# A change to a kernel

A Trainium2 kernel in Tile. Each change is traced through the code before it is run; then its result is given, and at the end why.

## The inputs

The reference program's inputs, by name, type and shape:

~~~text
x: float32 [3125, 256]
src: int32 [103125]
dst: int32 [103125]
edge_attr_16: float32 [103125, 16]
edge_attr_4: float32 [103125, 4]
L0_gnn_Wp: float32 [256, 256]
L0_gnn_a_src: float32 [1, 8, 32]
L0_gnn_a_trg: float32 [1, 8, 32]
L0_gnn_Wskip: float32 [256, 256]
L0_gnn_bias: float32 [256]
L0_mix_Wqkv: float32 [256, 768]
L0_mix_Wproj: float32 [256, 256]
L0_mix_bproj: float32 [256]
L0_mix_ln_g: float32 [256]
L0_mix_ln_b: float32 [256]
L0_mix_Wg1: float32 [256, 64]
L0_mix_bg1: float32 [64]
L0_mix_Wg2: float32 [64, 256]
L0_mix_bg2: float32 [256]
L0_ffn_gamma: float32 [256]
L0_ffn_beta: float32 [256]
L0_ffn_Wr: float32 [256, 8]
L0_ffn_br: float32 [8]
L0_ffn_W1: float32 [8, 256, 512]
L0_ffn_b1: float32 [8, 512]
L0_ffn_W2: float32 [8, 512, 256]
L0_ffn_b2: float32 [8, 256]
L1_gnn_W1: float32 [4, 64, 256]
L1_gnn_a1: float32 [4, 128]
L1_gnn_W2: float32 [256, 256]
L1_gnn_a2: float32 [512]
L1_mix_Wq: float32 [256, 256]
L1_mix_Wk: float32 [256, 256]
L1_mix_Wv: float32 [256, 256]
L1_mix_Wm: float32 [256, 256]
L1_mix_W1: float32 [512, 512]
L1_mix_W2: float32 [512, 256]
L1_mix_g1: float32 [256]
L1_mix_b1: float32 [256]
L1_mix_g2: float32 [256]
L1_mix_b2: float32 [256]
L1_ffn_sW1: float32 [256, 256]
L1_ffn_sb1: float32 [256]
L1_ffn_sW2: float32 [256, 128]
L1_ffn_sb2: float32 [128]
L1_ffn_sW3: float32 [128, 256]
L1_ffn_sb3: float32 [256]
L1_ffn_eW1: float32 [4, 256, 128]
L1_ffn_eb1: float32 [4, 128]
L1_ffn_eW2: float32 [4, 128, 64]
L1_ffn_eb2: float32 [4, 64]
L1_ffn_eW3: float32 [4, 64, 256]
L1_ffn_eb3: float32 [4, 256]
L1_ffn_gW: float32 [256, 4]
L1_ffn_gb: float32 [4]
L2_gnn_W: float32 [256, 256]
L2_gnn_att_src: float32 [4, 64]
L2_gnn_att_dst: float32 [4, 64]
L2_gnn_bias: float32 [256]
L2_gnn_gamma: float32 [256]
L2_gnn_beta: float32 [256]
L2_mix_Wq: float32 [256, 256]
L2_mix_Wkv: float32 [512, 256]
L2_mix_Wproj: float32 [256, 256]
L2_mix_bproj: float32 [256]
L2_ffn_Wr: float32 [256, 8]
L2_ffn_br: float32 [8]
L2_ffn_W1: float32 [8, 256, 256]
L2_ffn_b1: float32 [8, 256]
L2_ffn_g1: float32 [8, 256]
L2_ffn_be1: float32 [8, 256]
L2_ffn_m1: float32 [8, 256]
L2_ffn_v1: float32 [8, 256]
L2_ffn_W2: float32 [8, 256, 256]
L2_ffn_b2: float32 [8, 256]
L2_ffn_g2: float32 [8, 256]
L2_ffn_be2: float32 [8, 256]
L2_ffn_m2: float32 [8, 256]
L2_ffn_v2: float32 [8, 256]
L2_ffn_Wo: float32 [8, 256, 256]
L2_ffn_bo: float32 [8, 256]
L3_gnn_W_n: float32 [256, 256]
L3_gnn_attn_l: float32 [8, 32, 4]
L3_gnn_attn_r: float32 [8, 32, 4]
L3_gnn_attn_m: float32 [8, 16, 4]
L3_mix_kln_weight: float32 [8, 1, 32]
L3_mix_kln_bias: float32 [8, 1, 32]
L3_mix_vln_weight: float32 [8, 1, 32]
L3_mix_vln_bias: float32 [8, 1, 32]
L3_ffn_W1: float32 [256, 1024]
L3_ffn_b1: float32 [1024]
L3_ffn_Wg: float32 [1024, 8]
L3_ffn_bg: float32 [8]
L3_ffn_Wd: float32 [8, 1024, 256]
L3_ffn_bd: float32 [8, 256]
~~~

## The kernel

This version passes the check below. Parts that the changes do not touch are left out, as marked.

~~~python
from contextlib import ExitStack
from types import SimpleNamespace
import numpy as np
import concourse.bacc as bacc
import concourse.bass as bass
import concourse.tile as tile
from concourse import mybir
from concourse.bass_utils import run_bass_kernel_spmd
F32 = mybir.dt.float32
BF16 = mybir.dt.bfloat16
I32 = mybir.dt.int32
I16 = mybir.dt.int16
U8 = mybir.dt.uint8
AF = mybir.ActivationFunctionType
OP = mybir.AluOpType
AX = mybir.AxisListType
PSUM = bass.MemoryType.PSUM
DRAM = bass.MemoryType.DRAM
P = 128
N = 3125
TP = 125
NT = N // TP
C = 256
KC = C // P
NE = 806
EP = P * NE
CH = 13
# ... lines 28 to 32 left out
NS = -(-N // P)
GN = 5
NG = N // GN
# ... lines 36 to 40 left out
SC = 8
NE2 = 808
MARGIN = 4
HID = 1024
ENDS = [(0, 3), (3, 3), (6, 3), (9, 3), (12, 3), (15, 3), (18, 3), (21, 2), (23, 2)]
# ... lines 46 to 52 stand in the diff
    return bass.AP(tensor=ap.tensor, offset=ap.offset + offset, ap=[list(d) for d in dims])
class Net:
    def __init__(self, ctx, tc, ins):
        self.tc, self.nc, self.ins = tc, tc.nc, ins
# ... lines 57 to 59 left out
        self.dram = ctx.enter_context(tc.tile_pool(name="dram", bufs=1, space=DRAM))
        self.norms = ctx.enter_context(tc.tile_pool(name="norms", bufs=7))
# ... lines 62 to 64 left out
        self.ident = c.tile([P, P], F32, name="ident")
        nc.vector.tensor_scalar(self.ident, d, 0.0, None, op0=OP.is_equal)
# ... lines 67 to 74 left out
        self.ones = c.tile([P, P], F32, name="ones")
        nc.vector.memset(self.ones, 1.0)
        self.eps5 = c.tile([P, 1], F32, name="eps5")
        nc.vector.memset(self.eps5, 1e-5)
    def sort_edges(self):
        nc, tc, ins = self.nc, self.tc, self.ins
        self.rec = self.dram.tile([EP, ER], F32, name="rec")
        self.cnt_d = self.dram.tile([2, HI * P], F32, name="cnt_d")
        with ExitStack() as s:
# ... lines 84 to 135 left out
            for k in range(NCH):
                cs = slice(k * CH, (k + 1) * CH)
                row = w.tile([P, CH * P], I32, name="row")
# ... lines 139 to 190 left out
        self.same = c.tile([P, NE], F32, name="same")
# ... lines 192 to 255 left out
        for i, (t0, nt) in enumerate(groups):
# ... lines 257 to 268 left out
    def weight(self, pool, name, rows=C):
        w = self.ins[name]
        t = pool.tile([min(rows, P), max(rows // P, 1), w.shape[-1]], F32, name="w_" + name)
        self.nc.sync.dma_start(t, w.rearrange("(k p) f -> p k f", p=min(rows, P)))
        return t
# ... lines 274 to 287 left out
    def gnn_nodes(self, name, xT, H, EC):
        nc, tc = self.nc, self.tc
        D = C // H
        HW = H * (D + 1)
# ... lines 292 to 330 left out
    def gnn_edges(self, name, H, EC, slope, masked=False):
        nc, tc = self.nc, self.tc
        D = C // H
        HW = H * (D + 1)
        W = HW + EC
        sums = self.dram.tile([EP, HW + H], F32, name="sums_" + name, tag="sums")
# ... lines 337 to 430 left out
    def gnn_gather(self, att, sums, carry, H, eps=None, loop_slope=None):
        nc, tc = self.nc, self.tc
        D = C // H
        HW = H * (D + 1)
# ... lines 435 to 527 left out
    def row(self, pool, name, parts=TP):
        v = self.ins[name]
        n = v.shape[-1]
        t = pool.tile([parts, n], F32, name="r_" + name)
        self.nc.scalar.dma_start(t, dview(v, 0, [[0, parts], [1, n]]))
        return t
    def experts(self, pool, name, E, rows, queues=None):
# ... lines 535 to 540 left out
    def layernorm(self, out, src, group=None):
# ... lines 542 to 545 left out
        t0, nt = group
# ... lines 547 to 554 left out
        t0, nt = group
# ... lines 556 to 564 left out
        t0, nt = group
# ... lines 566 to 576 left out
    def first_max(self, pool, v, tag):
        nc = self.nc
        _, n, E = v.shape
# ... lines 580 to 584 left out
        one = pool.tile([TP, n, E], F32, name="one_" + tag)
        nc.vector.tensor_tensor(one, v, mx[:, :, None].to_broadcast([TP, n, E]), OP.is_equal)
        nc.vector.tensor_mul(one, one, back_b)
        at = pool.tile([TP, n], F32, name="at_" + tag)
# ... lines 589 to 591 left out
    def top2(self, pool, v):
        nc = self.nc
        _, n, E = v.shape
# ... lines 595 to 611 left out
    def exponents(self, pool, v):
        nc = self.nc
        _, n, E = v.shape
# ... lines 615 to 620 left out
    def shares(self, pool, p):
        nc = self.nc
        _, n, E = p.shape
# ... lines 624 to 630 left out
        E = w.shape[-1]
# ... lines 632 to 638 left out
    def add_weighted_biases(self, pool, psum, x, wf, b):
        nc = self.nc
        _, n, E = wf.shape
# ... lines 642 to 649 left out
    def mm(self, p, pairs):
        for i, (a, b) in enumerate(pairs):
            self.nc.tensor.matmul(p, a, b, start=(i == 0), stop=(i == len(pairs) - 1))
# ... lines 653 to 660 left out
    def mix0(self, x, xn, xT):
        nc, tc = self.nc, self.tc
        with ExitStack() as s:
# ... lines 664 to 673 left out
            bproj = self.row(c, "L0_mix_bproj", parts=1)
            gate = c.tile([P, KC, N], F32, name="gate")
# ... lines 676 to 693 left out
            with tc.tile_pool(name="m0k", bufs=1) as kp:
# ... lines 695 to 709 left out
                for t in range(NT):
                    ts = slice(t * TP, (t + 1) * TP)
                    p = ps.tile([TP, C], F32, name="p_tr")
                    for m in range(KC):
                        nc.tensor.transpose(p[:, m * P:(m + 1) * P], kT[:, m, ts], self.ident)
# ... lines 715 to 719 left out
                    nc.scalar.activation(v, p, AF.Copy)
                    for m in range(KC):
                        ms = slice(m * P, (m + 1) * P)
# ... lines 723 to 726 left out
            for t0, nt in GROUPS:
                n = nt * TP
                cs = slice(t0 * TP, t0 * TP + n)
                og = w.tile([P, KC, 512], F32, name="og")
                for m in range(KC):
# ... lines 732 to 734 left out
                    nc.scalar.activation(q[:, :n], p[:, :n], AF.Copy)
                    p = ps.tile([P, 512], F32, name="p_tr")
                    nc.tensor.matmul(p[:, :n], ctxt[:, m, :], q[:, :n], start=True, stop=True)
                    nc.vector.tensor_mul(og[:, m, :n], p[:, :n], gate[:, m, cs])
                for t in range(nt):
                    p = ps.tile([TP, C], F32, name="p_a")
                    self.mm(p, [(og[:, m, t * TP:(t + 1) * TP], wproj[:, m, :]) for m in range(KC)]
# ... lines 742 to 754 stand in the diff
            nc.vector.scalar_tensor_tensor(x[:, t, :], r, -1.0, x[:, t, :], op0=OP.add, op1=OP.add)
    def ffn0_weights(self, c):
        nc = self.nc
        E = 8
        w1 = self.experts(c, "L0_ffn_W1", E, C)
        w2 = self.experts(c, "L0_ffn_W2", E, 512)
        b1 = self.vecs(c, "L0_ffn_b1", E, 512)
        b2 = c.tile([E, C], F32, name="b2")
        nc.sync.dma_start(b2, self.ins["L0_ffn_b2"])
        wr = self.weight(c, "L0_ffn_Wr")
        br = self.row(c, "L0_ffn_br")
        g, b = self.vec(c, "L0_ffn_gamma"), self.vec(c, "L0_ffn_beta")
        return w1, w2, b1, b2, wr, br, g, b
    def ffn0(self, x, xn, xT, weights):
        nc, tc = self.nc, self.tc
        E, F = 8, 4
        with ExitStack() as s:
# ... lines 772 to 774 left out
            w1, w2, b1, b2, wr, br, g, b = weights
# ... lines 776 to 778 left out
            wf = self.top2(c, self.scores(c, ps, xT, NT, wr, br))
            self.add_weighted_biases(w, ps, x, wf, b2)
            for t0, nt in GROUPS:
                n = nt * TP
                cs = slice(t0 * TP, t0 * TP + n)
# ... lines 784 to 794 left out
    def keys_values(self, c, w, x, xn, xT, wkv, work, add=lambda i: None):
# ... lines 796 to 847 left out
    def mix1(self, x, xn, xT, work=iter(()), results=None):
        nc, tc = self.nc, self.tc
        with ExitStack() as s:
# ... lines 851 to 855 left out
            wkv = c.tile([P, KC, 2 * C], F32, name="wkv")
# ... lines 857 to 865 left out
            g1, b1 = self.vec(c, "L1_mix_g1"), self.vec(c, "L1_mix_b1")
# ... lines 867 to 922 left out
    def elu(self, w, att, t0=0, nt=NT):
# ... lines 924 to 929 left out
        E = 4
# ... lines 931 to 951 left out
        E = 4
# ... lines 953 to 1016 left out
    def gnn2_out(self, x, xn, att, weights, t0=0, nt=NT):
# ... lines 1018 to 1034 left out
    def mix2(self, x, xn, xT, work=iter(())):
# ... lines 1036 to 1064 left out
        E = 8
# ... lines 1066 to 1070 left out
        nc.scalar.activation(var, var, AF.Sqrt, bias=eps, scale=1.0)
# ... lines 1072 to 1079 left out
        E = 8
        wr, br = self.weight(c, "L2_ffn_Wr"), self.row(c, "L2_ffn_br")
# ... lines 1082 to 1091 left out
        t0, nt = GROUPS[0]
        self.layernorm(xn, x, GROUPS[0])
        for k in range(KC):
            p = ps.tile([P, 4, TP], F32, name="p_o")
# ... lines 1096 to 1098 left out
    def ffn2(self, x, xn, xT, weights, tail=None, between=None):
        nc, tc = self.nc, self.tc
        E = 8
# ... lines 1102 to 1193 left out
        for t0, nt in GROUPS:
# ... lines 1195 to 1240 left out
        for t0 in range(0, NT, 2):
# ... lines 1242 to 1248 left out
    def ffn3_weights(self, c):
        nc = self.nc
        E, F = 8, 8
# ... lines 1252 to 1255 left out
        b1 = self.vec(c, "L3_ffn_b1", rows=1024)
# ... lines 1257 to 1260 left out
    def ffn3(self, x, xn, xT, weights, out):
        nc, tc = self.nc, self.tc
        E, F = 8, 8
        with ExitStack() as s:
            w = s.enter_context(tc.tile_pool(name="f3w", bufs=2))
            ps = s.enter_context(tc.tile_pool(name="f3p", bufs=2, space=PSUM))
            wd, w1, b1, wg, bg, bd = weights
            self.layernorm(xn, x)
            self.transposed(ps, xT, xn)
            for t0, nt in GROUPS:
# ... lines 1271 to 1278 left out
                _, one = self.first_max(w, prob, "1")
# ... lines 1280 to 1295 left out
    def attend(self, name, xT, H, EC, slope, masked=False):
        self.gnn_nodes(name, xT, H, EC)
        return self.gnn_edges(name, H, EC, slope, masked)
class Dense(Net):
    def prepare(self, pool, xT):
        nc, tc, ins = self.nc, self.tc, self.ins
        self.seg_d = self.dram.tile([2, TP, GN, SEG], F32, name="seg_d")
        self.ok = pool.tile([1, 1], I32, name="ok")
        with ExitStack() as s:
# ... lines 1305 to 1315 left out
            at = w.tile([TP, GN], F32, name="at")
# ... lines 1317 to 1328 left out
            def edges():
# ... lines 1330 to 1353 left out
                more = w.tile([TP, 1], F32, name="more")
# ... lines 1355 to 1359 left out
                for t in range(NT):
                    c0, c1 = self.columns(t)
                    nc.gpsimd.memset(under[:, c0:self.columns(t + 1)[0] if t < NT - 1 else NE], float((t + 1) * TP))
                    nc.gpsimd.memset(above[:, self.columns(t - 1)[1] if t else 0:c1], float(t * TP))
                nc.vector.tensor_tensor(above, dst, above, OP.is_ge)
                nc.vector.tensor_tensor(under, dst, under, OP.is_lt)
                nc.vector.tensor_mul(above, above, under)
                nc.vector.tensor_reduce(found[:, 1:2], above, AX.X, OP.add)
# ... lines 1368 to 1374 stand in the diff
                group = yield
            p_f = ps.tile([1, 2], F32, name="p_e")
            nc.tensor.matmul(p_f, self.ones[:, 0:1], found, start=True, stop=True)
# ... lines 1378 to 1380 left out
            for i, op in enumerate((OP.max, OP.min)):
# ... lines 1382 to 1384 left out
            for i, op in enumerate((OP.max, OP.min)):
                nc.tensor.transpose(p[:, i, :], ends[:, i, :], self.ident[:TP, :TP])
                nc.vector.tensor_reduce(both[:, i:i + 1], p[:, i, :], AX.X, op)
            edge = w.tile([1, 2], F32, name="edge")
            for i, op in enumerate((OP.max, OP.min)):
                p = ps.tile([1, 16], F32, name="p_e")
                nc.tensor.transpose(p, both[:, i:i + 1], self.ident[:16, :16])
# ... lines 1392 to 1399 left out
            self.mm(p_w, [(self.ones[:, 0:1], wk[:, k, :]) for k in range(KC)])
# ... lines 1401 to 1409 left out
    def begin(self, pool, x, xn, xT):
        nc, tc = self.nc, self.tc
        self.ctx_d = self.dram.tile([P, KC * (P + 1)], F32, name="ctx_d")
        with ExitStack() as s:
            c = s.enter_context(tc.tile_pool(name="c0", bufs=1))
# ... lines 1415 to 1418 left out
            wkv = self.keys_weight(c)
# ... lines 1420 to 1424 left out
            for i, (t0, nt) in enumerate(GROUPS):
# ... lines 1426 to 1429 left out
                if i < BEFORE:
                    for t in range(t0, t0 + nt):
                        self.context_tile(w, ps, p_ctx, xT, wkv, t)
            self.context_bank(w, p_ctx, False)
            part = c.tile([P, KC, P + 1], F32, name="ctx_part")
            nc.scalar.activation(part, p_ctx, AF.Copy)
            nc.sync.dma_start(self.ctx_d, part.rearrange("p m f -> p (m f)"))
            next(checks, None)
    def keys_weight(self, c, name="w_kv"):
        wkv = c.tile([P, KC, 2 * C], F32, name=name)
        self.nc.gpsimd.dma_start(wkv, self.ins["L0_mix_Wqkv"][:, C:].rearrange("(k p) f -> p k f", p=P))
        return wkv
    def context_tile(self, w, ps, p_ctx, xT, wkv, t):
        nc = self.nc
        p = ps.tile([P, 2 * C], F32, name="p_a")[:TP]
        self.mm(p, [(xT[:, k, t * TP:(t + 1) * TP], wkv[:, k, :]) for k in range(KC)])
# ... lines 1446 to 1449 left out
        nc.scalar.activation(v[:, :, :P], p[:, C:].rearrange("p (m f) -> p m f", m=KC), AF.Copy)
        nc.gpsimd.memset(v[:, :, P], 1.0)
        for m in range(KC):
            nc.tensor.matmul(p_ctx[:, m, :], ek[:, m * P:(m + 1) * P], v[:, m, :], start=False, stop=False)
    def context_bank(self, w, p_ctx, start):
        nc = self.nc
# ... lines 1456 to 1465 stand in the diff
            self.context_bank(w, p_ctx, True)
            for t in range(4 * BEFORE, NT):
                self.context_tile(w, ps, p_ctx, xT, wkv, t)
                yield
            self.context_bank(w, p_ctx, False)
            ctx = w.tile([P, KC, 512], F32, name="xnnT")[:, :, :P + 1]
            nc.sync.dma_start(ctx, self.ctx_d.rearrange("p (m f) -> p m f", m=KC))
            nc.vector.tensor_add(ctx, ctx, p_ctx)
        inv = c.tile([P, KC], F32, name="inv")
        nc.vector.reciprocal(inv, ctx[:, :, P])
        for m in range(KC):
            nc.vector.scalar_tensor_tensor(ctx[:, m, :P], ctx[:, m, :P], inv[:, m:m + 1], self.heads, op0=OP.mult, op1=OP.mult)
        yield
        for k in range(KC):
            p = ps.tile([P, 512], F32, name="p_a")
            for m in range(KC):
                nc.tensor.transpose(p[:, m * P:(m + 1) * P], wq[:, k, m * P:(m + 1) * P], self.ident)
            wt = w.tile([P, C], F32, name="wq_t")
            nc.vector.tensor_copy(wt, p[:, :C])
            p = ps.tile([P, 512], F32, name="p_a")
            for m in range(KC):
                nc.tensor.matmul(p[:, m * P:(m + 1) * P], wt[:, m * P:(m + 1) * P], ctx[:, m, :P], start=True, stop=True)
            nc.vector.tensor_copy(fold[:, k, :], p[:, :C])
            yield
    def columns(self, t):
# ... lines 1491 to 1497 stand in the diff
            c = s.enter_context(tc.tile_pool(name="cnt", bufs=1))
            w = s.enter_context(tc.tile_pool(name="cntw", bufs=2))
            wo = s.enter_context(tc.tile_pool(name="cnto", bufs=1))
            wf = s.enter_context(tc.tile_pool(name="cntf", bufs=1))
# ... lines 1502 to 1508 left out
            for i, name in enumerate(("lo_t", "key_t")):
                R = 2 if i else 1
                t = c.tile([P, NG, 2, R], BF16, name=name)
                for b in range(GN):
                    p = ps.tile([P, 4, KEYS], F32, name="p_cnt")
                    for j in range(2):
                        nc.tensor.transpose(p[:, j, :TP], seg[i][:, b, j * P:(j + 1) * P], self.ident[:TP, :TP])
                    for r in range(R):
                        nc.scalar.activation(t[:, b * TP:(b + 1) * TP, :, r], p[:, :2, :TP].rearrange("p i g -> p g i"), AF.Copy)
# ... lines 1518 to 1526 left out
            stage = None
            done, steps = 0, -(-NG // B)
            order = [g0 for k in BLOCKS for g0 in range(k * 50, min(k * 50 + 50, NG), B)]
            for step, g0 in enumerate(order):
                n = min(B, NG - g0)
                m = 2 * n
                lo = lo_t[:, g0:g0 + n].rearrange("p g i r -> p (g i r)")
                key = key_t[:, g0:g0 + n].rearrange("p g i r -> p (g i) r")
# ... lines 1535 to 1540 left out
                at = g0 * GN % 250
                if at == 0:
                    stage = w.tile([P, NS, 250], U8, name="stage")
                    far = wf.tile([P, NS, 250], BF16, name="far") if g0 * GN // 250 in FAR else None
                for u in range(0, n, 4):
# ... lines 1546 to 1551 left out
                    o = stage[:, :, at + u * GN:at + (u + m) * GN]
                    nc.scalar.activation(o.rearrange("p t (g d) -> p t g d", d=GN),
                                         p[:, :m, :].rearrange("p g (t d) -> p t g d", d=GN), AF.Copy)
                    if far is not None:
                        nc.scalar.activation(far[:, :, at + u * GN:at + (u + m) * GN].rearrange("p t (g d) -> p t g d", d=GN),
# ... lines 1557 to 1563 stand in the diff
                while done < (step + 1) * PIECES0 // steps:
                    next(work, None)
                    done += 1
            for _ in work:
                pass
    def mix0_pieces(self, x, xn, xT, nodes, c, w):
# ... lines 1570 to 1588 stand in the diff
                xnn = xn[:, t0:t0 + nt, :]
                self.layernorm(xn, xn, (t0, nt))
                yield
                xnnT = w.tile([P, KC, 512], F32, name="xnnT")
                for k in range(KC):
                    p = ps.tile([P, 512], F32, name="p_a")
                    for t in range(nt):
                        nc.tensor.transpose(p[:, t * TP:(t + 1) * TP], xnn[:, t, k * P:(k + 1) * P], self.ident[:TP, :TP])
                    nc.scalar.activation(xnnT[:, k, :n], p[:, :n], AF.Identity, bias=b[:, k:k + 1], scale=g[:, k:k + 1])
# ... lines 1598 to 1601 left out
                nc.scalar.activation(hg[:, :n], p[:64, :n], AF.Gelu, bias=bg1[:, 0:1], scale=1.0)
                yield
                gate = w.tile([P, KC, 512], F32, name="gate")
                for m in range(KC):
                    p = ps.tile([P, 512], F32, name="p_a")
                    self.mm(p[:, :n], [(wg2[:, 0, m * P:(m + 1) * P], hg[:, :n])])
                    nc.scalar.activation(gate[:, m, :n], p[:, :n], AF.Sigmoid, bias=bg2[:, m:m + 1], scale=1.0)
                yield
                for m in range(KC):
                    p = ps.tile([P, 512], F32, name="p_a")
                    self.mm(p[:, :n], [(fold[:, k, m * P:(m + 1) * P], xT[:, k, cs]) for k in range(KC)])
                    nc.vector.tensor_mul(gate[:, m, :n], p[:, :n], gate[:, m, :n])
                yield
                for t in range(0, nt, 2):
                    p = ps.tile([TP, 2, C], F32, name="p_a")
                    for i in range(min(2, nt - t)):
                        self.mm(p[:, i, :], [(gate[:, m, (t + i) * TP:(t + i + 1) * TP], wproj[:, m, :]) for m in range(KC)])
# ... lines 1619 to 1621 left out
    def nodes(self, c, name, H):
        HW = C + H
        return (c.tile([P, NS, HW + 31], F32, name="zs"), c.tile([P, NS, H], F32, name="bar"),
                self.dram.tile([H, N], F32, name="q_" + name))
    def logs(self, c, name, H):
        return c.tile([P, 2, NS, H], F32, name="log_s"), self.dram.tile([H, N], F32, name="log_" + name)
    def node_pieces(self, nodes, name, xT, H, slope, w, ps, logs=None):
        nc = self.nc
        zs, bar, q_d = nodes
        D = C // H
        HW = H * (D + 1)
        gw = self.gnn_weight(w, ps, name, H, "p_a")
        es = w.tile([P, NS, H], F32, name="es")
        nc.gpsimd.memset(es[:, NS - 1, :], 0.0)
        nc.gpsimd.memset(zs[:, NS - 1, :], 0.0)
        nc.gpsimd.memset(zs[:, :, HW:], 0.0)
        yield GROUPS[0][1]
        at = 0
        for t0, nt in GROUPS:
            cs = slice(t0 * TP, (t0 + nt) * TP)
            p = ps.tile([P, 512], F32, name="p_a")[:H, :nt * TP]
            self.mm(p, [(gw[:, k, C + H:], xT[:, k, cs]) for k in range(KC)])
            q = w.tile([64, 512], F32, name="hg")[:H, :nt * TP]
            nc.scalar.activation(q, p, AF.Exp, scale=1.0 - slope)
            nc.sync.dma_start(q_d[:, cs], q)
            if logs:
                e = w.tile([P, KC, 512], F32, name="gate")[:H, 0, :nt * TP]
                nc.scalar.activation(e, p, AF.Copy)
                nc.sync.dma_start(logs[1][:, cs], e)
            yield t0 + nt
            while at < NS and min((at + 1) * P, N) <= (t0 + nt) * TP:
                t, at = at, at + 1
                n = min(P, N - t * P)
                p = ps.tile([P, 512], F32, name="p_a")[:, :C + H]
                self.mm(p[:n], [(xT[:, k, t * P:t * P + n], gw[:, k, :C + H]) for k in range(KC)])
                zh = zs[:n, t, :HW].rearrange("p (h d) -> p h d", h=H)
                nc.scalar.activation(zh[:, :, :D], p[:n, :C].rearrange("p (h d) -> p h d", h=H), AF.Copy)
                nc.vector.tensor_copy(es[:n, t, :], p[:n, C:])
                yield t0 + nt + (4 if at < NS and min((at + 1) * P, N) > (t0 + nt) * TP else 0)
        nc.scalar.activation(bar, es, AF.Exp, scale=slope - 1.0)
        if logs:
            nc.gpsimd.tensor_copy(logs[0][:, 0], es)
            nc.gpsimd.tensor_scalar(logs[0][:, 1], es, slope - 1.0, None, op0=OP.mult)
        nc.scalar.activation(es, es, AF.Exp)
        nc.vector.tensor_scalar(es, es, 2.0 ** -30, None, op0=OP.mult)
        yield
        for h in range(H):
            zh = zs[:, :, h * (D + 1):(h + 1) * (D + 1)]
            nc.vector.tensor_mul(zh[:, :, :D], zh[:, :, :D], es[:, :, h:h + 1].to_broadcast([P, NS, D]))
            nc.vector.tensor_copy(zh[:, :, D], es[:, :, h])
            if h % 2:
                yield
    def dense_nodes(self, c, name, xT, H, slope):
        nodes = self.nodes(c, name, H)
        with self.tc.tile_pool(name="dn", bufs=1) as w, self.tc.tile_pool(name="dnp", bufs=4, space=PSUM) as ps:
            for _ in self.node_pieces(nodes, name, xT, H, slope, w, ps):
                pass
        return nodes
    def beside(self, c, name, xT, H, slope, mix):
        nodes = self.nodes(c, name, H)
        with self.tc.tile_pool(name="dn", bufs=1) as w, self.tc.tile_pool(name="dnp", bufs=1, space=PSUM) as ps:
            work = self.node_pieces(nodes, name, xT, H, slope, w, ps)
            mix(work)
            for _ in work:
                pass
        return nodes
    def weigh(self, w, q, bar, a, n, K, width=875):
        pt = w.tile([P, width], F32, name="pt")
        self.nc.vector.scalar_tensor_tensor(pt[:K, :n], q, bar, a[:K, :n], op0=OP.max, op1=OP.mult)
        return pt
    def count_tile(self, w, t, d0, n, loops, width=875):
# ... lines 1693 to 1705 stand in the diff
        zs, bar, q_d, log_s, log_d = nodes
        ENGINES = {mybir.EngineType.PE, mybir.EngineType.DVE, mybir.EngineType.Activation, mybir.EngineType.Pool, mybir.EngineType.SP}
        with ExitStack() as s:
            def room(name, bufs, **kw):
# ... lines 1710 to 1728 left out
            def turned(o, k, wait, write):
                for _ in range(wait):
                    yield
                p = ps_t.tile([P, 4, P], F32, name="p_o")[:TP]
                for j in range(k):
                    nc.tensor.transpose(p[:, j, :], o[:, j * TP:(j + 1) * TP], self.ident)
# ... lines 1735 to 1751 left out
            def near_counts(n):
                c, _ = near[n // NS]
                counts[n] = self.count_tile(wa, n % NS, c * TP, nq, False, nq)
            def near_weigh(n):
                u, t = divmod(n, NS)
                h = near[u][1]
                a, K = counts.pop(n)
# ... lines 1759 to 1765 left out
            def near_sums(n):
                u, t = divmod(n, NS)
                c, h = near[u]
                K = min(P, N - t * P)
# ... lines 1770 to 1785 left out
            def far_counts(m):
                t = m % NS
                K = min(P, N - t * P)
                fars[m] = wa.tile([P, nr], BF16, name="a_far", bufs=3)
                nc.sync.dma_start(fars[m][:K], self.far_d[t, :K, :])
            def far_weigh(m):
                u, t = divmod(m, NS)
                K = min(P, N - t * P)
# ... lines 1794 to 1803 left out
            def far_sums(m):
                u, t = divmod(m, NS)
                K = min(P, N - t * P)
# ... lines 1807 to 1810 left out
                for b in range(3):
                    for i in range(2):
                        z = (2 * u + i) * W
                        nc.tensor.matmul(far_accs[u][b][64 * i:64 * i + 64, :n], zs[:K, t, z:z + 64], fs[i][:K, b * n:(b + 1) * n],
                                         start=(t == 0), stop=(t == NS - 1))
                if t == NS - 1:
                    for b, acc in enumerate(far_accs.pop(u)):
                        c = f0 + 3 * b
                        turns.append(turned(evict(acc, n), 3, 4 if b == 0 else 0,
                                            att[:, c:c + 3, 2 * u * D:(2 * u + 2) * D].rearrange("p t (j d) -> p t j d", d=D)))
                    if 2 * u + 2 == H:
                        ends.append(then(we, ps_e, f0, nf))
            near = [(c, h) for c in (n0, n0 + nn) for h in range(H)]
            NN, NF = len(near) * NS, H // 2 * NS
            qs, counts, pts, here, accs, logs, fars, far_pts, far_accs = ({} for _ in range(9))
            with tc.manual_schedule(engines=ENGINES):
# ... lines 1827 to 1835 left out
                for n in range(NN + 1):
                    if n < NN:
                        u, t = divmod(n, NS)
                        near_weigh(n)
                        if n + 4 < NN:
# ... lines 1841 to 1847 stand in the diff
                                far_counts(m + 2)
                            v, k = divmod(m, NS)
                            if k == NS - 1 and v + 1 < H // 2:
                                for i in range(2):
# ... lines 1852 to 1857 stand in the diff
                    piece(n % 3 and m <= NF)
                while turns:
                    piece()
                in_loop.close()
                banks.append(room("dapl", 7, space=PSUM))
                ends.append(then(we, ps_e, n0 + nn, nn))
                while ends:
                    ends = [e for e in ends if next(e, self) is not self]
    def dense(self, att, nodes, then, loops=False, early=None):
# ... lines 1867 to 1869 left out
        zs, bar, q_d = nodes
        with ExitStack() as s:
            wq = s.enter_context(tc.tile_pool(name="daq", bufs=6))
            wa = s.enter_context(tc.tile_pool(name="daa", bufs=4))
            wp = s.enter_context(tc.tile_pool(name="dap", bufs=7))
            wo = s.enter_context(tc.tile_pool(name="dao", bufs=1))
# ... lines 1876 to 1878 left out
            for t0, nt in ((0, 6), (6, 6), (12, 6), (18, 7)):
                d0, n = t0 * TP, nt * TP
# ... lines 1881 to 1883 left out
                for i in range(4):
                    qs.append(wq.tile([P, 875], F32, name="q_head"))
                    nc.scalar.dma_start(qs[i][:, :n], dview(q_d, i * N + d0, [[0, P], [1, n]]))
                acc = [ps1.tile([P, 2, 512], F32, name=f"acc{i}") for i in range(3)]
                with tc.manual_schedule(engines={mybir.EngineType.PE}):
                    for t in range(NS):
                        a, K = self.count_tile(wa, t, d0, n, loops)
# ... lines 1891 to 1915 left out
                    p = ps.tile([TP, 3, P], F32, name="p_o")
# ... lines 1917 to 1930 left out
    def dense_one(self, x, name, xT, slope):
        nc, tc = self.nc, self.tc
        with ExitStack() as s:
# ... lines 1934 to 1937 left out
            wa = s.enter_context(tc.tile_pool(name="daa", bufs=4))
            wp = s.enter_context(tc.tile_pool(name="dap", bufs=6))
            wo = s.enter_context(tc.tile_pool(name="dao", bufs=4))
            ps = s.enter_context(tc.tile_pool(name="dapp", bufs=2, space=PSUM))
            for t0, nt in GROUPS:
                d0, n = t0 * TP, nt * TP
                acc = [ps.tile([TP, C + 1], F32, name=f"acc{i}") for i in range(nt)]
                for t in range(NS):
                    a, K = self.count_tile(wa, t, d0, n, False)
# ... lines 1947 to 1956 left out
    def edge_weights(self, c):
        nc, ins = self.nc, self.ins
# ... lines 1959 to 1966 left out
        with ExitStack() as s:
# ... lines 1968 to 1974 left out
            row = w.tile([P, NE2], I32, name="dst_in")
# ... lines 1976 to 1980 left out
    def edge_attention(self, x, xT, weights, pieces, then):
        nc, tc, ins = self.nc, self.tc, self.ins
        H, D, EC = 8, 32, 32
        HW = H * (D + 1)
# ... lines 1985 to 2027 left out
                rows[i] = w.tile([TP, SC * P], I16, name="row", bufs=4)
# ... lines 2029 to 2138 left out
    def route(self, c, one, nj):
        nc, tc = self.nc, self.tc
        _, T, E = one.shape
# ... lines 2142 to 2170 left out
            steps = w.tile([TP, NT], F32, name="steps")
# ... lines 2172 to 2235 left out
    def route3_weights(self, c):
        w1 = self.weight(c, "L3_ffn_W1")
        b1 = self.vec(c, "L3_ffn_b1", rows=1024)
        return w1, b1, self.weight(c, "L3_ffn_Wg", rows=1024), self.row(c, "L3_ffn_bg")
    def room3(self, xT):
        a, b = xT.rearrange("p k n -> p (k n)"), self.xn_all.rearrange("p t c -> p (t c)")
        Q = 8 * C
        parts = [a[:, i * Q:(i + 1) * Q] for i in range(3)] + [b[:, i * Q:(i + 1) * Q] for i in range(2)]
# ... lines 2244 to 2254 left out
    def hidden3(self, w, ps, x, room, t0, nt, weights, ones, hid_d):
        nc = self.nc
        E, F = 8, 8
        w1, b1, wg, bg = weights
        n = nt * TP
        _, xn, xT = room
# ... lines 2261 to 2296 left out
        _, one = self.first_max(w, prob, "1")
# ... lines 2298 to 2303 left out
        for t in range(nt):
            for i in range(2):
# ... lines 2306 to 2308 left out
                row = w.tile([P, 513], F32, name="hid_row", bufs=4)[:TP]
# ... lines 2310 to 2314 left out
    def routed3(self, ones, hid_d, parts, out):
        nc, tc = self.nc, self.tc
        E, F = 8, 8
        NJ = (N + E * (P - 1)) // P
        y_d = self.dram.tile([N + NJ * P, C], F32, name="y_d")
        with ExitStack() as s:
# ... lines 2321 to 2331 left out
            def rows(j):
# ... lines 2333 to 2336 left out
                for i in range(2):
# ... lines 2338 to 2342 left out
                    else:
                        nc.scalar.activation(hts[j][:, :4, :], p, AF.Copy)
# ... lines 2345 to 2358 left out
            for i, q in enumerate((nc.sync, nc.scalar)):
# ... lines 2360 to 2362 left out
    def matrix_rows(self, pool, name, queue=None):
        E, n = self.ins[name].shape
        t = pool.tile([P, E * n], F32, name="m_" + name)
        (queue or self.nc.scalar).dma_start(t, dview(self.ins[name], 0, [[0, P], [1, E * n]]))
        return t
    def gate0_weights(self, c, hold):
        E = 8
        return (self.weight(c, "L0_ffn_Wr"), self.row(c, "L0_ffn_br"), self.vec(c, "L0_ffn_gamma"), self.vec(c, "L0_ffn_beta"),
                c.tile([TP, 2, NT, E], BF16, name="one_e"), hold.tile([TP, 2, NT], F32, name="share"))
# ... lines 2372 to 2378 stand in the diff
        ys, es = {}, {}
        for k in range(nt + 3):
# ... lines 2381 to 2387 stand in the diff
                nc.vector.tensor_add(x[:, t, :], x[:, t, :], xn[:, t, :])
                st = self.norms.tile([TP, nc.vector.BN_STATS_DIM], F32, name="bn_st")
                nc.vector.bn_stats(st, x[:, t, :])
                nc.vector.bn_aggr(mv[:, k - 3, :], st)
            yield k < nt
            if k < nt:
                t = t0 + k
                nc.vector.tensor_add(xn[:, t, :], xn[:, t, :], ys.pop(k))
# ... lines 2396 to 2402 left out
        nc.scalar.activation(rstd[:, :nt], mv[:, :nt, 1], AF.Sqrt, bias=self.eps10[:TP], scale=1.0 + 1e-5)
        yield
        nc.vector.reciprocal(rstd[:, :nt], rstd[:, :nt])
# ... lines 2406 to 2411 stand in the diff
                t = t0 + k
                nc.scalar.activation(xn[:, t, :], x[:, t, :], AF.Identity, bias=off[:, k:k + 1], scale=rstd[:, k:k + 1])
            self.part_dma(nc.sync, xn_d.rearrange("(p t) f -> p t f", p=TP)[:, t0 + a:t0 + a + na, :], xn[:, t0 + a:t0 + a + na, :])
            yield
            for k in range(KC):
                p = ps.tile([P, 512], F32, name="p_o")
                for t in range(na):
                    nc.tensor.transpose(p[:, t * TP:(t + 1) * TP], xn[:, t0 + a + t, k * P:(k + 1) * P], self.ident[:TP, :TP])
# ... lines 2420 to 2428 stand in the diff
        tops = []
        for i in range(2):
            m, one = self.first_max(w, v, "12"[i])
            tops.append(m)
            nc.vector.tensor_copy(ones[:, i, ts, :], one)
            yield
# ... lines 2435 to 2445 left out
    def routed0_weights(self, c):
        nc, ins = self.nc, self.ins
        E = 8
        w1 = c.tile([P, KC, 2, E, C], F32, name="w1_0")
        w2 = c.tile([P, 4, E, C], F32, name="w2_0")
        b1 = c.tile([P, 2, E, C], F32, name="b1_0")
# ... lines 2452 to 2454 left out
        for i in range(2):
            nc.sync.dma_start(b1[:, i], dview(ins["L0_ffn_b1"], i * C, [[0, P], [2 * C, E], [1, C]]))
        for e in range(E):
            nc.sync.dma_start(w2[:, :, e, :], ins["L0_ffn_W2"][e].rearrange("(k p) f -> p k f", p=P))
        return w1, w2, b1, self.matrix_rows(c, "L0_ffn_b2", nc.sync)
    def routed0(self, x, xn, xT, xn_d, gate, weights):
        nc, tc = self.nc, self.tc
        E = 8
        NJ = (2 * N + E * (P - 1)) // P
        y_d = self.dram.tile([2 * N + NJ * P, C], F32, name="y0_d")
        _, _, g, b, ones, share = gate
        w1, w2, b1, b2 = weights
        with ExitStack() as s:
# ... lines 2468 to 2506 left out
            steps = ((0, fetch), (2, lambda j: rows(j, 0)), (3, first), (2, lambda j: rows(j, 1)), (4, turn), (5, second))
            with tc.manual_schedule(engines={mybir.EngineType.PE, mybir.EngineType.DVE}):
                for j in range(NJ + 5):
                    for back, step in steps:
                        if 0 <= j - back < NJ:
                            step(j - back)
        return y_d
    def results0(self, pool, y_d, share, x, xn):
        nc = self.nc
        landed = {}
        def load(i):
            t0, nt = GROUPS[i]
            landed[i] = xn[:, t0:t0 + nt, :], pool.tile([TP, 4, C], F32, name="y_in")[:, :nt, :]
            for r, y in enumerate(landed[i]):
                own = y_d[r * N:(r + 1) * N, :].rearrange("(p t) f -> p t f", p=TP)
                self.part_dma(nc.gpsimd if r else nc.sync, y, own[:, t0:t0 + nt, :])
        def add(i):
            t0, nt = GROUPS[i]
            for r, y in enumerate(landed[i]):
# ... lines 2526 to 2529 left out
    def scatter(self, y_d, to, j, y, group):
        st = self.nc.gpsimd.indirect_dma_start(out=y_d, out_offset=bass.IndirectOffsetOnAxis(ap=to[:, j:j + 1], axis=0),
                                               in_=y, in_offset=None)
        self.tc.declare_no_dep(st.ins, group=group, reason="each place has a row of its own")
        self.tc.add_to_no_dep_group(group, st.ins)
    def run(self, x_in, out):
        nc, tc = self.nc, self.tc
        self.setup_dense()
        pool = self.ctx.enter_context(tc.tile_pool(name="x", bufs=1))
        x = pool.tile([TP, NT, C], F32, name="x")
        self.xn_all = pool.tile([P, NT, C], F32, name="xn")
# ... lines 2541 to 2547 stand in the diff
        ok = nc.values_load(self.ok[0:1, 0:1], min_val=0, max_val=1)
        with tc.If(ok > 0) as either:
            with ExitStack() as late:
# ... lines 2551 to 2553 left out
    def layers(self, x, xn, xT, out, late):
        nc, tc = self.nc, self.tc
        xn_d = self.dram.tile([N, C], F32, name="xn_d")
        with tc.tile_pool(name="hold", bufs=1) as hold:
            with tc.tile_pool(name="skip", bufs=1) as sp:
                held = []
                s = ExitStack()
                da = s.enter_context(tc.tile_pool(name="da", bufs=1))
                nodes = self.nodes(da, "g0", 8) + self.logs(da, "g0", 8)
# ... lines 2563 to 2569 stand in the diff
            with tc.tile_pool(name="da", bufs=1) as c, tc.tile_pool(name="elu", bufs=2) as w:
                nodes = self.beside(c, "g1", xT, 4, 0.01, lambda work: self.mix1(x, xn, xT, work, results))
                self.dense(xn, nodes, lambda t0, nt: self.elu(w, xn, t0, nt))
        with tc.tile_pool(name="at_p", bufs=4, space=PSUM) as ps:
            self.transposed(ps, xT, xn)
        with tc.tile_pool(name="ffn1", bufs=1) as wp:
            weights = self.ffn1_weights(wp)
            self.dense_one(x, "g1b", xT, 0.01)
            self.ffn1(x, xn, xT, weights)
        norms = self.ffn2_norms(late.enter_context(tc.tile_pool(name="bn2", bufs=1)))
        right = ExitStack()
        rp = right.enter_context(tc.tile_pool(name="att2", bufs=1, side="right"))
        att = rp.tile([TP, NT, C], F32, name="att")
        gw = self.gnn2_weights(rp)
        with tc.tile_pool(name="node2", bufs=1) as ap:
            nodes = self.beside(ap, "g2", xT, 4, 0.2, lambda work: self.mix2(x, xn, xT, work))
            tail = self.dense(att, nodes, lambda t0, nt: self.gnn2_out(x, xn, att, gw, t0, nt), loops=True,
                              early=lambda ps: self.ffn2_first(x, xn, xT, ps))
        with tc.tile_pool(name="layer3", bufs=1) as lp:
            ones = lp.tile([TP, NT, 8], BF16, name="one_e")
            hid_d = self.dram.tile([N, HID + 1 + C], F32, name="hid_d")
            room = self.room3(xT)
            with tc.tile_pool(name="edges", bufs=1, reuse_waits="tile") as ep:
# ... lines 2593 to 2596 left out
                with tc.tile_pool(name="ffn2", bufs=1, reuse_waits="tile") as wp:
# ... lines 2598 to 2604 left out
    def general(self, x, xn, xT, out):
# ... lines 2606 to 2609 left out
        sums, carry = self.attend("g0", xT, 8, 8, 0.2)
        self.mix0(x, xn, xT)
        with tc.tile_pool(name="ffn0", bufs=1) as wp:
            weights = self.ffn0_weights(wp)
            self.gnn_gather(xn, sums, carry, 8, eps=1e-16)
            with tc.tile_pool(name="g0", bufs=2) as w, tc.tile_pool(name="g0p", bufs=2, space=PSUM) as ps:
# ... lines 2616 to 2618 left out
        sums, carry = self.attend("g1", xT, 4, 4, 0.01)
# ... lines 2620 to 2626 left out
        sums, carry = self.attend("g1b", xT, 1, 1, 0.01)
        with tc.tile_pool(name="ffn1", bufs=1) as wp:
            weights = self.ffn1_weights(wp)
# ... lines 2630 to 2633 left out
        sums, carry = self.attend("g2", xT, 4, 4, 0.2)
        self.mix2(x, xn, xT)
        with tc.tile_pool(name="ffn2", bufs=1, reuse_waits="tile") as wp:
            weights = self.ffn2_weights(wp, self.ffn2_norms(wp))
            with tc.tile_pool(name="att2", bufs=1) as ap:
                att = ap.tile([TP, NT, C], F32, name="att")
# ... lines 2640 to 2644 left out
        sums, carry = self.attend("g3", xT, 8, 32, 0.2, masked=True)
# ... lines 2646 to 2648 left out
        with tc.tile_pool(name="ffn3", bufs=1) as wp:
            weights = self.ffn3_weights(wp)
# ... lines 2651 to 2653 left out
def head_blocks(a):
    H, D, T = a.shape
# ... lines 2656 to 2672 left out
    at = np.arange(NR)[:, None] * ROW + np.arange(SEG)[None]
# ... lines 2674 to 2704 left out
    ins = {k: nc.dram_tensor("in_" + k, v.shape, mybir.dt.from_np(v.dtype), kind="ExternalInput").ap()
           for k, v in arrays.items()}
# ... lines 2707 to 2712 left out
~~~

## The check

Each version is built for the chip and then run in the instruction-level simulator with its race detector on. The run must end, and the outputs must be finite and agree with the reference within bounds. A version can fail by a data race, a semaphore race, a deadlock, NaN or inf, wrong values, a read of memory that it has not written, or a refusal by the build. The simulator fills memory that was never written with NaN and refuses most reads of bytes that still belong to an earlier tile. Tile gives a tile its slot at its first write; tiles of one tag take their slots in the order in which the code first writes them, while other ready work may be reordered; a deadlock over slots is found when the kernel is built. The race detector takes semaphore waits and drains, with what follows from them, as order. Queue order serves between TensorE's matmuls and transposes, except in the row-tile case below; on another engine it does not order a compute instruction's write after an earlier compute instruction's read, whatever the distance. It also counts as data races, when nothing orders them, two engines on one PSUM bank and 32-partition quadrant, reads included; two matmuls from different row tiles of one tiling mode into one bank and quadrant; and two Pool instructions in which different Q7 cores both read or both write the same 16 partitions, the cores being counted from each operand's start partition. A wait on an engine's compute instruction covers its earlier compute instructions. Most reads of SBUF or PSUM bytes last written under another tensor's name are refused, padding included.

## Change 1, to the kernel above

~~~diff
--- before.py
+++ after.py
@@ -46,7 +46,8 @@
 NEAR0 = (0, 8)
 FAR0 = (16, 9)
 FAR = [8, 9, 10, 11, 12]
-BLOCKS = [8, 0, 9, 1, 10, 2, 11, 3, 12, 4, 5, 6, 7]
+BLOCKS = [8, 0, 1, 9, 2, 10, 3, 4, 11, 5, 12, 6, 7]
+PARTS = ((0, 1000), (1000, 2000), (2000, N))
 BEFORE = 4
 GROUPS = [(0, 4), (4, 4), (8, 4), (12, 4), (16, 3), (19, 3), (22, 3)]
 def dview(ap, offset, dims):
@@ -742,13 +743,19 @@
                             + [(self.ones[:1, :TP], bproj)])
                     nc.vector.tensor_add(x[:, t0 + t, :], x[:, t0 + t, :], p)
     def gnn0_weights(self, c):
-        return self.weight(c, "L0_gnn_Wskip"), self.row(c, "L0_gnn_bias", parts=1)
+        nc = self.nc
+        bias = c.tile([P, C], F32, name="bias_row")
+        nc.gpsimd.memset(bias, 0.0)
+        nc.scalar.dma_start(bias[:1], dview(self.ins["L0_gnn_bias"], 0, [[0, 1], [1, C]]))
+        shift = self.row(c, "L0_mix_bproj")
+        nc.vector.tensor_scalar(shift, shift, -1.0, None, op0=OP.add)
+        return self.weight(c, "L0_gnn_Wskip"), bias, shift
     def gnn0_out(self, w, ps, x, xT, att, weights, t0, nt):
         nc = self.nc
-        wskip, bias = weights
+        wskip, bias, _ = weights
         for t in range(t0, t0 + nt):
             p = ps.tile([P, 4, P], F32, name="p_o").rearrange("p a b -> p (a b)")[:TP, :C]
-            self.mm(p, [(xT[:, k, t * TP:(t + 1) * TP], wskip[:, k, :]) for k in range(KC)] + [(self.ones[:1, :TP], bias)])
+            self.mm(p, [(xT[:, k, t * TP:(t + 1) * TP], wskip[:, k, :]) for k in range(KC)] + [(self.ones[:, :TP], bias)])
             nc.vector.tensor_add(att[:, t, :], att[:, t, :], p)
             r = w.tile([TP, C], F32, name="elu_r1")
             self.elu_plus_1(w, r, att[:, t, :], "")
@@ -1368,7 +1375,7 @@
                 return found
             group = yield
             while group:
-                if group == GROUPS[3]:
+                if group == GROUPS[-1]:
                     found = edges()
                 for t in range(group[0], sum(group)):
                     self.mm(p_ends[:, t, :], [(xT[:, k, t * TP:(t + 1) * TP], gw[:, k, C:]) for k in range(KC)])
@@ -1456,10 +1463,9 @@
         zero = w.tile([TP, C + KC * (P + 1)], F32, name="ekv")[:1, :KC * (P + 1)]
         nc.vector.memset(zero, 0.0)
         nc.tensor.matmul(p_ctx.rearrange("p m f -> p (m f)"), zero[:, :P], zero, start=start, stop=not start)
-    def fold_pieces(self, c, w, ps, xT, fold):
+    def fold_pieces(self, c, w, ps, xT, fold, wkv):
         nc = self.nc
         with self.tc.tile_pool(name="foldp", bufs=1, space=PSUM) as ps1:
-            wkv = self.keys_weight(w, "gate")
             wq = w.tile([P, KC, C], F32, name="gwt_g0")
             nc.sync.dma_start(wq, self.ins["L0_mix_Wqkv"][:, :C].rearrange("(k p) f -> p k f", p=P))
             p_ctx = ps1.tile([P, KC, P + 1], F32, name="p_ctx")
@@ -1491,7 +1497,7 @@
         return max(0, t * TP * 33 // P - MARGIN), min(NE, -(-(t + 1) * TP * 33 // P) + MARGIN)
     def counts(self, pieces, later):
         nc, tc = self.nc, self.tc
-        self.count_d = self.dram.tile([NS, P, N], U8, name="count_d")
+        self.count_d = [self.dram.tile([NS, P, b - a], U8, name=f"count_d{i}") for i, (a, b) in enumerate(PARTS)]
         self.far_d = self.dram.tile([NS, P, FAR0[1] * TP], BF16, name="far_d")
         B = 10
         with ExitStack() as s:
@@ -1557,7 +1563,10 @@
                                              p[:, :m, :].rearrange("p g (t d) -> p t g d", d=GN), AF.Copy)
                 if at + n * GN == 250 or g0 + n == NG:
                     d0, nd = g0 * GN - at, at + n * GN
-                    nc.sync.dma_start(self.count_d[:, :, d0:d0 + nd].rearrange("t p d -> p t d"), stage[:, :, :nd])
+                    part = min(d0 // 1000, 2)
+                    c0 = d0 - PARTS[part][0]
+                    (nc.scalar if step == steps - 1 else nc.sync).dma_start(
+                        self.count_d[part][:, :, c0:c0 + nd].rearrange("t p d -> p t d"), stage[:, :, :nd])
                     if far is not None:
                         f0 = FAR.index(d0 // 250) * 250
                         nc.sync.dma_start(self.far_d[:, :, f0:f0 + nd].rearrange("t p d -> p t d"), far[:, :, :nd])
@@ -1570,19 +1579,18 @@
         nc, tc = self.nc, self.tc
         with ExitStack() as s:
             ps = s.enter_context(tc.tile_pool(name="m0p", bufs=3, space=PSUM))
-            for _ in self.node_pieces(nodes[:3], "g0", xT, 8, 0.2, w, ps, nodes[3:]):
+            for i, _ in enumerate(self.node_pieces(nodes[:3], "g0", xT, 8, 0.2, w, ps, nodes[3:])):
+                if i == len(GROUPS) + NS:
+                    wkv = self.keys_weight(w, "gate")
                 yield
             wproj = self.weight(c, "L0_mix_Wproj")
             wg1 = self.weight(c, "L0_mix_Wg1")
             wg2 = self.weight(c, "L0_mix_Wg2", rows=64)
             g, b = self.vec(c, "L0_mix_ln_g"), self.vec(c, "L0_mix_ln_b")
             bg1, bg2 = self.vec(c, "L0_mix_bg1", rows=64), self.vec(c, "L0_mix_bg2")
-            bproj = self.row(c, "L0_mix_bproj")
-            nc.vector.tensor_scalar(bproj, bproj, -1.0, None, op0=OP.add)
             fold = c.tile([P, KC, C], F32, name="fold")
-            for _ in self.fold_pieces(c, w, ps, xT, fold):
+            for _ in self.fold_pieces(c, w, ps, xT, fold, wkv):
                 yield
-            nc.gpsimd.tensor_add(x, x, bproj[:, None, :].to_broadcast([TP, NT, C]))
             for t0, nt in GROUPS:
                 n = nt * TP
                 cs = slice(t0 * TP, t0 * TP + n)
@@ -1693,13 +1701,16 @@
         nc = self.nc
         K = min(P, N - t * P)
         a = w.tile([P, width], U8, name="a")
-        nc.sync.dma_start(a[:K, :n], self.count_d[t, :K, d0:d0 + n])
+        for part, (c0, c1) in zip(self.count_d, PARTS):
+            b0, b1 = max(c0, d0), min(c1, d0 + n)
+            if b0 < b1:
+                nc.sync.dma_start(a[:K, b0 - d0:b1 - d0], part[t, :K, b0 - c0:b1 - c0])
         if loops:
             lo, hi = max(t * P, d0), min(t * P + K, d0 + n)
             if lo < hi:
                 nc.vector.tensor_add(a[:K, lo - d0:hi - d0], a[:K, lo - d0:hi - d0], self.ident[:K, lo - t * P:hi - t * P])
         return a, K
-    def dense_pairs(self, att, nodes, then):
+    def dense_pairs(self, att, nodes, then, ahead):
         nc, tc = self.nc, self.tc
         H, D = 8, 32
         W = D + 1
@@ -1841,7 +1852,7 @@
                             near_counts(n + 4)
                         if t == 2 and u + 1 < len(near):
                             near_rows(u + 1)
-                    if m <= NF and n >= 3.7 * m:
+                    if m <= NF and n >= 3.5 * m:
                         if m < NF:
                             far_weigh(m)
                             if m + 2 < NF:
@@ -1852,6 +1863,8 @@
                                     far_rows(v + 1, i)
                         if m:
                             far_sums(m - 1)
+                        if m < NT:
+                            ahead(m)
                         m += 1
                     if n:
                         near_sums(n - 1)
@@ -2372,7 +2385,7 @@
     def outputs0(self, w, ps, x, xn, xT, xn_d, skip, gate, t0, nt):
         nc = self.nc
         E = 8
-        wskip, bias = skip
+        wskip, bias, _ = skip
         wr, br, g, b, ones, share = gate
         ts = slice(t0, t0 + nt)
         mv = w.tile([TP, 9, 2], F32, name="mv")
@@ -2381,7 +2394,7 @@
             if k < nt:
                 t = t0 + k
                 ys[k] = ps.tile([P, 512], F32, name="p_o")[:TP, :C]
-                self.mm(ys[k], [(xT[:, i, t * TP:(t + 1) * TP], wskip[:, i, :]) for i in range(KC)] + [(self.ones[:1, :TP], bias)])
+                self.mm(ys[k], [(xT[:, i, t * TP:(t + 1) * TP], wskip[:, i, :]) for i in range(KC)] + [(self.ones[:, :TP], bias)])
             if k >= 3:
                 t = t0 + k - 3
                 nc.vector.scalar_tensor_tensor(xn[:, t, :], es.pop(k - 3), 1.0, xn[:, t, :], op0=OP.min, op1=OP.add)
@@ -2406,6 +2419,7 @@
         off = w.tile([TP, 9], F32, name="off")
         nc.vector.scalar_tensor_tensor(off[:, :nt], mv[:, :nt, 0], -1.0, rstd[:, :nt], op0=OP.mult, op1=OP.mult)
         yield
+        side = w.tile([P, 512], F32, name="side", bufs=1)
         parts = [(a, min(4 if nt == 8 else 3, nt - a)) for a in range(0, nt, 4 if nt == 8 else 3)]
         for a, na in parts:
             for k in range(a, a + na):
@@ -2420,9 +2434,17 @@
                 yield True
                 nc.scalar.activation(xT[:, k, (t0 + a) * TP:(t0 + a + na) * TP], p[:, :na * TP], AF.Identity, bias=b[:, k:k + 1], scale=g[:, k:k + 1])
                 yield
+            p = ps.tile([P, 512], F32, name="p_o")[:E, :na * TP]
+            self.mm(p, [(wr[:, k, :], xT[:, k, (t0 + a) * TP:(t0 + a + na) * TP]) for k in range(KC)])
+            yield True
+            i = a // parts[0][1]
+            nc.scalar.activation(side[32 * i:32 * i + E, :na * TP], p, AF.Copy)
+            yield
         p = ps.tile([P, 512], F32, name="p_o")[:TP, :nt * E].rearrange("p (t e) -> p t e", e=E)
         for t in range(nt):
-            self.mm(p[:, t, :], [(xT[:, k, (t0 + t) * TP:(t0 + t + 1) * TP], wr[:, k, :]) for k in range(KC)])
+            i, u = divmod(t, parts[0][1])
+            r = slice(32 * i, 32 * i + E)
+            nc.tensor.transpose(p[:, t, :], side[r, u * TP:(u + 1) * TP], self.ident[r, r])
         yield True
         v = w.tile([TP, 9, E], F32, name="score", bufs=1)[:, :nt, :]
         nc.vector.tensor_add(v, p, br[:, None, :].to_broadcast([TP, nt, E]))
@@ -2541,7 +2563,7 @@
         xn = self.xn_all[:TP]
         xT = pool.tile([P, KC, N], F32, name="xT")
         x_v = x_in.rearrange("(t p) c -> p t c", p=TP)
-        for i, (t0, nt) in enumerate(((0, 4), (4, 4), (8, 8), (16, 9))):
+        for i, (t0, nt) in enumerate(GROUPS):
             self.part_dma(nc.scalar if i % 2 else nc.sync, x[:, t0:t0 + nt, :], x_v[:, t0:t0 + nt, :])
         out_v = out.rearrange("(t p) c -> p t c", p=TP)
         self.begin(pool, x, xn, xT)
@@ -2563,7 +2585,8 @@
                 self.counts(lambda c, w: self.mix0_pieces(x, xn, xT, nodes, c, w),
                             lambda: held.extend((self.gnn0_weights(sp), self.gate0_weights(sp, hold))))
                 skip, gate = held
-                self.dense_pairs(xn, nodes, lambda w, ps, t0, nt: self.outputs0(w, ps, x, xn, xT, xn_d, skip, gate, t0, nt))
+                self.dense_pairs(xn, nodes, lambda w, ps, t0, nt: self.outputs0(w, ps, x, xn, xT, xn_d, skip, gate, t0, nt),
+                                 lambda t: nc.gpsimd.tensor_add(x[:, t, :], x[:, t, :], skip[-1]))
                 s.close()
                 with tc.tile_pool(name="ffn0", bufs=1, reuse_waits="tile") as wp:
                     results = self.routed0(x, xn, xT, xn_d, gate, self.routed0_weights(wp)), gate[-1]
~~~

### Trace

1. Hunks in order.
- `BLOCKS` is reordered; `PARTS` is new.
- `gnn0_weights`: `bias` becomes a zero-filled [128, 256] tile with row 0 loaded; new `shift` = bproj − 1, [125, 256], in pool `sp`.
- `gnn0_out`: three weights; the bias matmul contracts over 128 rows of `ones`.
- `prepare`: `edges()` moves from `GROUPS[3]` to `GROUPS[-1]`.
- `fold_pieces`: `wkv` is passed in.
- `counts`: `count_d` becomes three DRAM tiles of widths 1000, 1000, 1125.
- The `stage` store picks a part; the last store goes on the scalar queue.
- `mix0_pieces`: the `wkv` load (tag of name "gate", pool `w`) moves into the `node_pieces` loop; the `bproj` add is removed.
- `count_tile`: one load per overlapping part; `dense_pairs` gains `ahead`.
- Far pacing goes from 3.7 to 3.5; `ahead(m)` runs for m < 25.
- `outputs0`: 128-row bias; new SBUF tile `side`; scores are computed as [8, n], copied to `side[32*i:32*i+8]`, and transposed into one `p_o` PSUM tile.
- `x` loads follow `GROUPS`; `ahead` is a GpSimd add into `x[:, t, :]`.

2. Does `BLOCKS` still cover everything? It holds 0 to 12 once each. NG = 625, so block 12 spans g0 = 600, 610, 620 with n = 10, 10, 5. `order` has 12·5 + 3 = 63 entries and `steps` = ceil(625/10) = 63. The last step, 62, is block 7, g0 = 390, at = 1950 % 250 = 200, and 200 + 50 = 250 triggers the scalar-queue store.

3. Do the stores fit their parts? d0 = 250k. For k = 0..3, part 0 with c0 up to 750 and end 1000. For k = 4..7, part 1 likewise. For k = 8..11, part 2 with c0 = 0..750. For k = 12, d0 = 3000, `min(3, 2)` = 2, c0 = 1000, nd = 100 + 25 = 125, end 1125, which equals the width. All columns of every part are written under that part's name.

4. `count_tile` with d0 = 750, n = 750: part 0 gives b0 = 750, b1 = 1000, into `a[:, 0:250]` from columns 750:1000. Part 1 gives 1000..1500, into `a[:, 250:750]` from 0:500. For d0 = 2250, n = 875, only part 2 applies, columns 250:1125. The pieces tile `a[:K, :n]` without gap or overlap.

5. Bias. `memset(bias, 0.0)` and then the DMA into `bias[:1]` are writes to one tile, which Tile orders by semaphore. `ones[:, :TP]` is [128, 125] and `bias` is [128, 256], so the sum is row 0 plus zeros. The unpacking `wskip, bias, _` matches the three returned values in both users.

6. Is the `wkv` trigger reached? `node_pieces` yields once at index 0, then 7 group yields and 25 node yields (NS = ceil(3125/128) = 25), indices 1..32. `len(GROUPS) + NS` = 32 is the last of these, so `wkv` is bound. The last `e` tile of tag "gate" was written and stored before the final group's yield, and after index 32 no "gate" tile appears in `node_pieces`. The tag order e…, wkv, gate… is unchanged, and the size [128, 2, 512] fp32 is equal, so no slot cycle forms.

7. `edges()` now runs at group (22, 3). `found` is read after the loop by `matmul(p_f, self.ones[:, 0:1], found, ...)`. The loop in `begin` enumerates `GROUPS`; the line that sends groups to the generator is left out.

8. Shift. `ahead(m)` runs for m = 0..24; NF = 4·25 = 100, so all 25 tiles are reached, the last at n = 84 (3.5·24). `outputs0` for the far group is appended at m − 1 = 99. With `NEAR0 = (0, 8)` the first near group ends only after 8·25 = 200 steps, so every add is traced before `tensor_add(x, x, xn)` and `bn_stats`. The printed readers in `mix0_pieces` use `xn` and `xT`, and lines 1619 to 1621 are left out. The far count finishes at n = 350 of NN = 400. Pool is among `ENGINES`; how `manual_schedule` places the add is not printed.

9. `side` writes. For nt = 8, `parts` = (0, 4), (4, 4); for nt = 9, (0, 3), (3, 3), (6, 3). `i = a // parts[0][1]` gives 0, 1 or 0, 1, 2. The score matmul has lhsT `wr[:, k, :]` [128, 8] and rhs [128, 500] or [128, 375], output [8, ≤500] within one bank, and start on k = 0. ScalarE copies partitions 0..7 of PSUM into partitions 32i..32i+7 of `side`. The reads `side[r, u*125:(u+1)*125]` reach at most column 500 or 375, all written by the copy of part i. No unwritten read arises.

10. The transposes. `p` is one `p_o` tile of [128, 512] fp32, 2 KiB per partition, one bank, viewed as [125, nt, 8]. For nt = 9:
- t = 0, 1, 2: r = 0:8, columns 0..23.
- t = 3, 4, 5: r = 32:40, columns 24..47.
- t = 6, 7, 8: r = 64:72, columns 48..71.

Both operands start at partition 32i, so the pair is legal, and the Trainium skill, "TensorE: Matmul & The Clock Gate", states that the row tile follows the partition where the operands start. The row tiles are therefore 0, 32 and 64, all in one tiling mode (K = 8, 125 output partitions). Every transpose writes partitions 0..124, all four quadrants of the same bank.

11. Does anything order t = 2 against t = 3? Both are TensorE instructions writing disjoint columns, with no instruction between them, and Tile gives two TensorE instructions queue order only. The waits in front of them are on ScalarE's copies into `side`. The copy for part 1 followed the part 1 score matmul, which precedes all the transposes, so that wait does not cover t = 2's completion. The Trainium skill, "PSUM — Partial Sum Buffer", warns that different row tiles cannot access one bank at the same time, that software must synchronise them, and that such writes raise a collision or give wrong sums. The check counts two matmuls from different row tiles of one tiling mode into one bank and quadrant as a race, when nothing orders them, and a transpose is a matmul. The pair t = 2, 3 (or t = 3, 4 for nt = 8) meets that definition. The replaced `self.mm` used 128-row operands from partition 0, a single row tile, so the conflict is new.

12. Remaining places. The `x` loads over `GROUPS` cover tiles 0..24 (4+4+4+4+3+3+3). Space grows by 2 KiB for `side` and about 1 KiB for `shift`, which moves from `c` to `sp`; the total cannot be formed from the printed lines.

13. Weighing. Indices, slots and values close in steps 2 to 9. The row-tile conflict in step 11 is present on every schedule, in each call of `outputs0` on the dense branch. A refusal for space or for an operand would come earlier but is only possible, not shown. The forecast is a data race on the `p_o` bank between the transposes from `side[0:8]` and `side[32:40]`.

Verdict before the run: it fails with a data race (chance of passing: 22 in 100).

### Result

The version failed with a data race.

~~~text
PsumBankConflict: PSUM bank conflict (core 0): PE WRITE(p_o_7488) and the earlier PE WRITE(p_o_7488) both use PSUM bank 0, partitions 0-31, and nothing orders them: the earlier instruction is PE instruction #4248 and engine PE is only synchronized with PE instructions through #4232. PSUM collision: two Tensor Engine matmuls from different row tiles (stationary operands at SBUF partitions 0 and 32, tiling mode 32x128) write the same PSUM bank quadrant (partitions 0-124 and 0-124) without ordering. The PE array runs different row tiles of one tiling mode concurrently; on trn2 this is NRT error 1004 (PSUM_COLLISION) at 4 or more fp32 columns per matmul and silently wrong sums at 1-2 columns.
Prior Instruction I-7492 :  PE Matmult out=[dt.float32@p_o_7488_set+24:[[512, 125], [1, 8]]] in=[dt.float32@ident_65_set:[[128, 8], [1, 8]], dt.float32@side_7103_set+375:[[512, 8], [1, 125]]] start_tensor_calc=True stop_tensor_calc=True is_transpose=True tile_size=(32, 128) tile_position=(0, 0) 
Current Instruction I-7493 :  PE Matmult out=[dt.float32@p_o_7488_set+32:[[512, 125], [1, 8]]] in=[dt.float32@ident_65_set+4128:[[128, 8], [1, 8]], dt.float32@side_7103_set+16384:[[512, 8], [1, 125]]] start_tensor_calc=True stop_tensor_calc=True is_transpose=True tile_size=(32, 128) tile_position=(32, 0) 
~~~

## Trying a fix

Step 11 found it: I-7492 reads `side` at offset 375 (part 0, row tile 0), I-7493 at 16384 = 32·512 (part 1, row tile 32), both writing `p_o_7488`. Reading `side` from partition 0 over 128 rows leaves one row tile, but needs its unwritten rows zeroed.

~~~diff
--- before.py
+++ after.py
@@ -2421,4 +2421,5 @@
         yield
         side = w.tile([P, 512], F32, name="side", bufs=1)
+        nc.gpsimd.memset(side, 0.0)
         parts = [(a, min(4 if nt == 8 else 3, nt - a)) for a in range(0, nt, 4 if nt == 8 else 3)]
         for a, na in parts:
@@ -2445,5 +2446,5 @@
             i, u = divmod(t, parts[0][1])
             r = slice(32 * i, 32 * i + E)
-            nc.tensor.transpose(p[:, t, :], side[r, u * TP:(u + 1) * TP], self.ident[r, r])
+            nc.tensor.matmul(p[:, t, :], side[:, u * TP:(u + 1) * TP], self.ident[:, r], start=True, stop=True)
         yield True
         v = w.tile([TP, 9, E], F32, name="score", bufs=1)[:, :nt, :]
~~~

Every product now contracts 128 rows from partition 0, and columns r of `ident` select the eight scores of part i, so queue order serves. All 512 columns of `side` are zeroed before the ScalarE copies, so no NaN enters. No space is added. The memset adds a slot wait on the previous reader, traced earlier. A second fault that the race hid, in the new `ahead` adds or the split `count_d`, is the main risk; passing stays likelier. Chance of passing: 79 in 100.

The patched version passed the check.

The run confirms that one row tile for all score products clears the race, and the check found no second fault behind it; the patched version was not run on a chip. The patch cures the fault: queue order serves within a row tile. It adds a memset on Pool and its waits. The adds in `ahead` and the split `count_d` passed with it, but no run tested either alone.

## Why change 1 failed

The deciding rule is that different row tiles of one tiling mode must not write one PSUM bank and quadrant at once, and that TensorE queue order does not separate them. The message and the Trainium skill, "PSUM — Partial Sum Buffer", agree on it. Before the change each score product contracted 128 rows from partition 0, a single row tile, so queue order covered it.

A chip would be harmed: at 8 fp32 columns per matmul, both sources give error 1004; not run on a chip.

The trace in hindsight. The forecast was right. Steps 10 and 11 decided it, and they hold. Step 11 named "t = 3, 4 for nt = 8", the pair in the message. The result settles the doubt in steps 12 and 13: the build refused neither the space nor an operand. Step 7 rested on left-out lines for the groups sent to the generator. Step 8 rested on left-out lines for the end of `mix0_pieces` and the near sizes, which it inferred from `NEAR0`. The trace named no second fault, and the patched version showed none.

To carry over. When a change slices matmul or transpose operands so that they fall in different row tiles, such as start partitions 0, 32 and 64 here, check where the outputs land. Different row tiles of one tiling mode writing one PSUM bank and quadrant need separate banks or quadrants, or a wait or an explicit drain between them, or operands widened to a single row tile, since TensorE queue order does not cover that case.
